# A change to a kernel

A Trainium2 kernel in raw Bass. Each change is traced through the code before it is run; then its result is given, and at the end why.

## The inputs

From the reference program:

~~~python
kernel_name = 'mk_hybrid_d1_jaxref_r8_817ec0'
~~~

The reference program's inputs, by name, type and shape:

~~~text
L0_attn_a_data: float32 [2, 512, 512]
L0_attn_a_mask: int32 [512, 512]
L0_attn_a_weight: float32 [512, 512]
L0_attn_a_bias: float32 [512]
L0_attn_b_in_proj_w: float32 [18560, 512]
L0_attn_b_conv_w: float32 [10240, 1, 4]
L0_attn_b_conv_b: float32 [10240]
L0_attn_b_dt_bias: float32 [128]
L0_attn_b_A_log: float32 [128]
L0_attn_b_D: float32 [128]
L0_attn_b_norm_w: float32 [8192]
L0_attn_b_out_proj_w: float32 [512, 8192]
L0_ffn_gate_w: int32 [512, 1792]
L0_ffn_gate_z: int32 [4, 1792]
L0_ffn_gate_s: float32 [4, 1792]
L0_ffn_up_w: int32 [512, 1792]
L0_ffn_up_z: int32 [4, 1792]
L0_ffn_up_s: float32 [4, 1792]
L0_ffn_down_w: int32 [1792, 512]
L0_ffn_down_z: int32 [14, 512]
L0_ffn_down_s: float32 [14, 512]
~~~

## The kernel

This version passes the check below. Parts that the changes do not touch are left out, as marked.

~~~python
from contextlib import ExitStack
import concourse.bass as bass
from concourse import mybir
# ... lines 4 to 10 stand in the diff
AX_X = mybir.AxisListType.X
B, S, D = 2, 512, 512
T = B * S // P
KT = D // P
# ... lines 15 to 19 left out
GU = 2 * KT * P
H, HD, NS, CS = 128, 64, 128, 128
G = 8
INNER = H * HD
CONV = INNER + 2 * G * NS
GATE_T, X_T, B_T, C_T, DT_T = 0, INNER // P, 2 * INNER // P, 2 * INNER // P + G, 2 * INNER // P + 2 * G
TAPS = 4
CPB = S // CS
HG = H // G
PAD = TAPS - 1
QG = HG // 2
PAIR = 2 * HD
JP = INNER // PAIR
K = B * JP
OFFC = CPB - 1
HALF = 4
# ... lines 36 to 42 stand in the diff
        def scope():
            inner = ExitStack()
            def sb(name, shape, dt=F32):
                return inner.enter_context(nc.sbuf_tensor(name, shape, dt))
            return inner, sb
        def banks(name):
            inner = ExitStack()
            return inner, [inner.enter_context(nc.psum_tensor(f"{name}{i}", [P, 512], F32)) for i in range(8)]
        banks_ctx, bank = banks("bank")
        ident = ctx.enter_context(nc.sbuf_tensor("ident", [P, P], F32))
        tri = ctx.enter_context(nc.sbuf_tensor("tri", [P, P], F32))
        ones = ctx.enter_context(nc.sbuf_tensor("ones", [P, P], F32))
# ... lines 55 to 87 left out
        def norm_center(wait, api, n, t):
# ... lines 89 to 91 left out
            api.tensor_scalar(n.xn[:, t % 2], n.x[:, t], n.mv[:, t, 0:1], n.rstd[:, t:t + 1],
                              ALU.subtract, ALU.mult).then_inc(n.xn_done, 1)
# ... lines 94 to 101 left out
        def norm_high(act, n, t):
            act.wait_ge(n.turned, t + 1)
            nc.scalar.activation(n.lnt[:, 0, :, t * P:(t + 1) * P],
                                 bank[4 + t % 4][:].rearrange("p (k c) -> p k c", k=KT),
                                 ACT.Copy).then_inc(n.hi_done, 1)
        def norm_low(dve, n, t):
            dve.wait_ge(n.hi_done, t + 1)
            nc.vector.tensor_tensor(n.lnt[:, 1, :, t * P:(t + 1) * P],
                                    bank[4 + t % 4][:].rearrange("p (k c) -> p k c", k=KT),
                                    n.lnt[:, 0, :, t * P:(t + 1) * P].bitcast(F32),
                                    ALU.subtract).then_inc(n.lo_done, 1)
        x_sb_ctx = ExitStack()
        xr = x_sb_ctx.enter_context(nc.sbuf_tensor("xr", [P, T, D], F32))
        ysq = x_sb_ctx.enter_context(nc.sbuf_tensor("ysq", [P, B * S], F32))
        eps_row = x_sb_ctx.enter_context(nc.sbuf_tensor("eps_row", [P, T], F32))
        class FfnTiles:
# ... lines 118 to 138 left out
            def load_gu(self, sp, p, j):
                def row(a):
                    return a[bass.ds(2 * p + j, 1)]
                sp.dma_start(self.gu_q[j][:], row(gu_w).rearrange("o p c -> p (o c)")).then_inc(self.gu_loaded[j], 16)
                sp.dma_start(self.gu_zr[j][:], row(gu_z).to_broadcast([P, GU])).then_inc(self.gu_loaded[j], 16)
                sp.dma_start(self.gu_sr[j][:], row(gu_s).to_broadcast([P, GU])).then_inc(self.gu_loaded[j], 16)
            def load_dn(self, sp, p, j):
                def row(a):
                    return a[bass.ds(2 * p + j, 1)]
                sp.dma_start(self.dn_q[:, j], row(dn_w).rearrange("o p c -> p (o c)")).then_inc(self.dn_loaded[j], 16)
                sp.dma_start(self.dn_zr[:, j], row(dn_z).to_broadcast([P, D])).then_inc(self.dn_loaded[j], 16)
                sp.dma_start(self.dn_sr[:, j], row(dn_s).to_broadcast([P, D])).then_inc(self.dn_loaded[j], 16)
        def ffn(name, tiles, dst, lead, also_load=None, also_after=None):
# ... lines 152 to 169 left out
            with nc.Block() as block:
# ... lines 171 to 186 left out
                def _(dve):
# ... lines 188 to 205 left out
                    def hidden(p, j, half):
# ... lines 207 to 212 left out
                        nc.vector.tensor_tensor(h[:, j, 1, half * TOK:(half + 1) * TOK], hf[:, half],
                                                h[:, j, 0, half * TOK:(half + 1) * TOK].bitcast(F32),
                                                ALU.subtract).then_inc(h_lo, 1)
# ... lines 216 to 257 left out
                def _(act):
                    def high_gu(p, j):
# ... lines 260 to 262 left out
                        nc.scalar.activation(gu[:, j, 0], gu_f[:], ACT.Copy).then_inc(gu_hi, 1)
                    def high_dn(p, j, first):
# ... lines 265 to 267 left out
                        nc.scalar.activation(dn[:, j, 0], dn_f[:], ACT.Copy).then_inc(dn_hi, 1)
# ... lines 269 to 294 left out
                def _(pe):
                    def body(p, last, first=False):
                        for j in range(2):
                            for half in range(2):
# ... lines 299 to 307 left out
                                for part, dst, done in ((0, g_bank, g_mm), (1, u_bank, u_mm)):
                                    for i, (k, (a, b)) in enumerate((k, ab) for k in range(KT) for ab in PASSES):
                                        c = (part * KT + k) * P
                                        mm = nc.tensor.matmul(dst[half][:], gu[:, j, b, c:c + P],
                                                              lnt[:, a, k, half * TOK:(half + 1) * TOK],
                                                              start=(i == 0), stop=(i == 3 * KT - 1))
                                    mm.then_inc(done, 1)
                        pe.wait_ge(dn_lo, 2 * p + 2)
                        for t in range(T):
# ... lines 317 to 320 left out
                            for i, (j, (a, b)) in enumerate((j, ab) for j in range(2) for ab in PASSES):
                                mm = nc.tensor.matmul(dn_bank[t % 4][:], h[:, j, a, t * P:(t + 1) * P], dn[:, j, b],
                                                      start=(i == 0), stop=(i == 5))
                            mm.then_inc(dn_mm, 1)
                    lead.tensor(pe, n)
                    body(0, False, True)
                    with pe.Fori(1, PAIRS - 1) as p:
                        body(p, False)
                    body(PAIRS - 1, True)
        NR, WR, WOR, OR = 2, 4, 2 * HALF - 1, 2 * HALF
# ... lines 331 to 344 stand in the diff
        d_col = sb("d_col", [P, JP])
        dtb_col = sb("dtb_col", [P, 1])
        m_stats = sb("m_stats", [P, T, 6])
        w_raw = sb("w_raw", [P, NR, KT * P])
        w_sb = sb("w_sb", [P, WR, 2, KT * P], F32R)
        m_w, m_stats_done = sem("m_weights_loaded"), sem("m_stats_done")
        w_loaded = [sem(f"w_loaded{j}") for j in range(NR)]
        def load_early(sp):
            sp.dma_start(cw[:], conv_w).then_inc(m_w, 16)
            sp.dma_start(cb[:], conv_b).then_inc(m_w, 16)
# ... lines 355 to 361 stand in the diff
            nc.vector.bn_stats(m_stats[:, t], xr[:, t]).then_inc(m_stats_done, 1)
        f1 = FfnTiles("f1", xr, False)
        na.lnt = f1.lnt
        scope_w, sb = scope()
        wa = sb("wa", [P, 2, KT, D], F32R)
        class Mixing:
# ... lines 368 to 371 left out
            mm, biased, res = sem("a_mm"), sem("a_biased"), sem("a_res")
            NB = D // BLK
            def sync(self, sp, tiles):
                x_tiles = x_in.rearrange("(t p) d -> p t d", p=P)
                sp.dma_start(mask_sb[:], mask_t).then_inc(self.mask_loaded, 16)
# ... lines 377 to 379 left out
                sp.dma_start(bias_sb[:], bias_a.to_broadcast([P, D])).then_inc(self.biased_in, 16)
# ... lines 381 to 383 left out
            def gpsimd(self, pool, n, low_gu):
                nc.gpsimd.memset(ident[:], 0.0).then_inc(consts_zero, 1)
# ... lines 386 to 405 left out
            def vector(self, dve, n, deq_gu):
# ... lines 407 to 425 left out
                for k in range(KT):
                    on = block_on[:, k * self.NB:(k + 1) * self.NB]
                    nc.vector.tensor_tensor(wa_raw[:, k].rearrange("p (n c) -> p n c", c=BLK),
                                            wa_raw[:, k].rearrange("p (n c) -> p n c", c=BLK),
                                            on.rearrange("p (m o) -> p m o", o=1).to_broadcast([P, self.NB, BLK]),
                                            ALU.mult).then_inc(self.masked, 1)
# ... lines 432 to 451 left out
                def feed(t):
                    dve.wait_ge(self.mm, t + 1)
# ... lines 454 to 468 left out
            def scalar(self, act, n, high_gu):
# ... lines 470 to 473 left out
                for k in range(KT):
                    act.wait_ge(self.masked, k + 1)
                    nc.scalar.activation(wa[:, 0, k], wa_raw[:, k], ACT.Copy).then_inc(self.hi, 1)
# ... lines 477 to 490 left out
            def mix(self, pe, t):
# ... lines 492 to 501 left out
                last.then_inc(self.mm, 1)
# ... lines 503 to 530 left out
        ffn("f1", f1, x_mid, Mixing(), load_early, mixer_stats)
        scope_w.close()
        f1.scope.close()
        acc = xr
        scope_s, sb = scope()
# ... lines 536 to 542 stand in the diff
        ARG = psum.enter_context(nc.psum_tensor("arg", [P, 2, S], F32))
        XT = psum.enter_context(nc.psum_tensor("xt", [P, S], F32))
        ST = psum.enter_context(nc.psum_tensor("st", [P, S], F32))
        YT = psum.enter_context(nc.psum_tensor("yt", [P, S], F32))
        xc = sb("xc", [P, 3, S])
        sz = sb("sz", [P, 3, S])
# ... lines 549 to 556 stand in the diff
        x_dec = sb("x_dec", [P, OFFC * PAIR])
        state = sb("state", [P, OFFC, PAIR])
        y = sb("y", [P, 2, S])
        scope_p, sbp = scope()
# ... lines 561 to 566 stand in the diff
        dt_h = sbp("dt_h", [P, B * S])
        a_dt = sbp("a_dt", [P, B, CPB * H])
        cum = sbp("cum", [P, T, CS])
# ... lines 570 to 577 stand in the diff
        wo_raw = sb("wo_raw", [P, 2, D])
        wo = sb("wo", [P, WOR, 2, D], F32R)
        ygs = sb("ygs", [P, OR, 2, S], F32R)
        scope_s.close()
        early.close()
        f2 = FfnTiles("f2", acc, True)
        e_x = sem("e_x_loaded")
# ... lines 585 to 608 stand in the diff
        yg_done, yg_hi, yg_lo = sem("yg_done"), sem("yg_hi"), sem("yg_lo")
        out_mm, acc_done = sem("out_mm"), sem("acc_done")
        NG = K // QG
        def need(eng, s, n):
            if n > 0:
                eng.wait_ge(s, n)
        def batch(k):
            return k // JP
        def pair(k):
            return k % JP
        def group(n):
            return n % G
        def bc_units(k):
            n, q = k // QG + 1, k % QG
# ... lines 623 to 632 left out
        RINGED = {}
# ... lines 634 to 656 left out
        RING_AT = sorted(RINGED, key=RINGED.get)
        def ring_bank(banked):
            return RING[RINGED[banked] % 3]
        def w_tile(unit):
            kind, i = unit
            if kind in "bc":
                return (B_T if kind == "b" else C_T) + group(i)
            return (X_T if kind == "x" else GATE_T) + pair(i)
        def unit_batch(unit):
            kind, i = unit
            return i // G if kind in "bc" else batch(i)
        def wo_of(k):
            return [k - 2] if 2 <= k <= K + 1 else []
        with nc.Block() as block:
            @block.sync
            def _(sp):
                def load_units(k):
                    for unit in units_of(k):
                        u = UNIT[unit]
                        if u < NR:
                            continue
                        sp.wait_ge(w_lo, u - NR + 1)
# ... lines 679 to 689 stand in the diff
                                 .rearrange("(o h) t -> o h t", o=1).to_broadcast([P, 2, OFFC * CS]))\
                        .then_inc(e_loaded[k % 2], 16)
# ... lines 692 to 707 stand in the diff
                    if k + 1 < K:
                        load_args(k + 1)
                    if k >= 1:
                        load_out(k - 1)
                sp.wait_ge(prj_mm, NU)
                f2.load_gu(sp, 0, 0)
                sp.dma_start(f2.x_end[:], x_mid.rearrange("(t p) d -> p t d", p=P)).then_inc(e_x, 16)
            @block.tensor
            def _(pe):
                def ring_free(banked):
                    at = RINGED[banked] - 3
                    if at < 0:
                        return
                    kind, i = RING_AT[at]
                    if kind in ("x", "b", "c"):
                        pe.wait_ge(conv_done, CONVED[kind, i] + 1)
                    elif kind == "z":
# ... lines 725 to 729 left out
                    else:
                        pe.wait_ge(acc_done, CPB * i[0] + i[1] + 1)
                def project(unit):
# ... lines 733 to 735 left out
                    for i, (k, (wp, xp)) in enumerate((k, ab) for k in range(KT) for ab in PASSES):
                        mm = nc.tensor.matmul(dst[:], w_sb[:, u % WR, wp, k * P:(k + 1) * P],
                                              lnt[:, xp, k, b * S:(b + 1) * S],
                                              start=(i == 0), stop=(i == 3 * KT - 1))
                    mm.then_inc(prj_mm, 1)
                def gram(n):
# ... lines 742 to 744 left out
                    for c in range(CPB):
                        mm = nc.tensor.matmul(dst[:, c * CS:(c + 1) * CS], bc[:, n % 2, 0, c * CS:(c + 1) * CS],
                                              bc[:, n % 2, 1, c * CS:(c + 1) * CS], start=True, stop=True)
                    mm.then_inc(gram_mm, 1)
                    ring_free(("btok", n))
                    dst = ring_bank(("btok", n))
                    for c in range(OFFC):
# ... lines 752 to 766 stand in the diff
                        pe.wait_ge(decq_done, B)
                    need(pe, xdec_done, k)
                    need(pe, xdt_done, k)
                    for c in range(CPB):
                        mm = nc.tensor.transpose(XT[:, c * CS:(c + 1) * CS], xc[:, k % 3, c * CS:(c + 1) * CS],
                                                 ident[:])
                    mm.then_inc(xt_mm, 1)
                def states(k):
                    pe.wait_ge(xdec_done, k + 1)
                    pe.wait_ge(btok_done, k // QG + 1)
                    if k == 0:
                        pe.wait_ge(last_done, B)
                    need(pe, st_done, k)
                    for c in range(OFFC):
                        mm = nc.tensor.matmul(ST[:, c * PAIR:(c + 1) * PAIR],
                                              b_tok[:, k // QG % 2, c * NS:(c + 1) * NS],
                                              x_dec[:, c * PAIR:(c + 1) * PAIR], start=True, stop=True)
                    mm.then_inc(st_mm, 1)
                def outputs(k):
                    pe.wait_ge(em_done, k + 1)
# ... lines 787 to 790 left out
                    for c in range(CPB):
                        for h in range(2):
                            at = (2 * c + h) * HD
                            mm = nc.tensor.matmul(YT[h * HD:(h + 1) * HD, c * CS:(c + 1) * CS],
# ... lines 795 to 798 left out
                        for h in range(2):
                            mm = nc.tensor.matmul(YT[h * HD:(h + 1) * HD, c * CS:(c + 1) * CS],
# ... lines 801 to 803 left out
                    mm.then_inc(yt_mm, 1)
                def project_out(i, t):
# ... lines 806 to 809 left out
                    for m, (j, (yp, wp)) in enumerate((j, ab) for j in range(HALF * i, HALF * (i + 1))
                                                      for ab in PASSES):
                        mm = nc.tensor.matmul(dst[:], ygs[:, j % OR, yp, t * P:(t + 1) * P], wo[:, j % WOR, wp],
                                              start=(m == 0), stop=(m == 3 * HALF - 1))
                    mm.then_inc(out_mm, 1)
                def turn_norm(t):
# ... lines 816 to 818 left out
                    for k in range(KT):
                        mm = nc.tensor.transpose(LN_BANK[t][:, k * P:(k + 1) * P], m_xn[:, t % 4, k * P:(k + 1) * P],
                                                 ident[:])
                    mm.then_inc(m_turned, 1)
                def project_dt(b):
                    pe.wait_ge(m_lo, 4 * b + 4)
                    pe.wait_ge(wdt_lo, 1)
                    for i, (k, (wp, xp)) in enumerate((k, ab) for k in range(KT) for ab in PASSES):
                        mm = nc.tensor.matmul(ARG[:, b], wdt[:, wp, k * P:(k + 1) * P], lnt[:, xp, k, b * S:(b + 1) * S],
                                              start=(i == 0), stop=(i == 3 * KT - 1))
                    mm.then_inc(dt_mm, 1)
                def turn_dt():
                    pe.wait_ge(dt_done, 1)
                    for b in range(B):
                        for c in range(CPB):
                            at = b * S + c * CS
                            mm = nc.tensor.transpose((XT, ST)[b][:, c * H:(c + 1) * H], dt_h[:, at:at + CS], ident[:])
                        mm.then_inc(dtt_mm, 1)
                def cumulate():
                    for b in range(B):
                        pe.wait_ge(adt_done, b + 1)
                        for c in range(CPB):
# ... lines 841 to 846 stand in the diff
                    for b in range(B):
                        nc.tensor.matmul((ST, YT)[b][:], ones[:],
                                         pre[:, b * S:(b + 1) * S],
                                         start=True, stop=True).then_inc(last_mm, 1)
                def turn_dec():
                    pe.wait_ge(dec_done, 1)
                    for b in range(B):
                        need(pe, decq_done, b)
                        for c in range(CPB):
                            at = b * S + c * CS
                            mm = nc.tensor.transpose(XT[:, c * H:(c + 1) * H], dec_h[:, at:at + CS],
                                                     ident[:])
                        mm.then_inc(dect_mm, 1)
# ... lines 860 to 866 left out
                project(("c", 0))
                project(("x", 0))
                turn_dt()
# ... lines 870 to 875 stand in the diff
                for k in range(STEPS):
                    if 0 < k < K - 1:
                        project(("x", k + 1))
# ... lines 879 to 885 stand in the diff
                    if k + 1 < K:
                        project(("z", k + 1))
                    if k < K:
# ... lines 889 to 894 left out
            def _(act):
                def w_high(unit):
                    u = UNIT[unit]
                    act.wait_ge(w_loaded[u % NR], 16 * (u // NR + 1))
                    need(act, prj_mm, u - WR + 1)
                    nc.scalar.activation(w_sb[:, u % WR, 0], w_raw[:, u % NR], ACT.Copy).then_inc(w_hi, 1)
                def tap(unit):
                    kind, i = unit
# ... lines 903 to 907 left out
                    else:
                        need(act, ce_done, QG * (i - 1))
                        dst = bc[:, i % 2, "bc".index(kind)]
                    nc.scalar.activation(dst, ring_bank(unit)[:], ACT.Identity, bias=cb[:, tile:tile + 1],
                                         scale=cw[:, tile, PAD:PAD + 1]).then_inc(tap_done, 1)
# ... lines 913 to 915 left out
                def activate_z(k):
                    act.wait_ge(prj_mm, UNIT["z", k] + 1)
                    need(act, yg_lo, k - 2)
                    nc.scalar.activation(sz[:, k % 3], ring_bank(("z", k))[:], ACT.Silu).then_inc(silu_z, 1)
                def activate_bc(n):
                    act.wait_ge(conv_done, CONVED["c", n] + 1)
                    part = bc[:, n % 2].rearrange("p i t -> p (i t)")
                    nc.scalar.activation(part, part, ACT.Silu).then_inc(silu_bc, 1)
                def copy_btok(n):
                    act.wait_ge(btok_mm, n + 1)
                    need(act, st_mm, QG * (n - 1))
# ... lines 927 to 937 stand in the diff
                def y_high(k):
                    act.wait_ge(yg_done, k + 1)
                    if k >= OR:
                        act.wait_ge(out_mm, CPB * ((k - OR) // HALF + 1))
                    nc.scalar.activation(ygs[:, k % OR, 0], sz[:, k % 3], ACT.Copy).then_inc(yg_hi, 1)
                def wo_high(j):
                    act.wait_ge(wo_loaded[j % 2], 16 * (j // 2 + 1))
                    if j >= WOR:
                        act.wait_ge(out_mm, CPB * ((j - WOR) // HALF + 1))
                    nc.scalar.activation(wo[:, j % WOR, 0], wo_raw[:, j % 2], ACT.Copy).then_inc(wo_hi, 1)
                def norm_high(t):
# ... lines 949 to 959 stand in the diff
                        w_high(("c", 0))
                act.wait_ge(a_in, 16)
                nc.scalar.activation(a_neg[:], a_neg[:], ACT.Exp).then_inc(softplus, 1)
                w_high(("x", 0))
                act.wait_ge(pre_done, B + 1)
# ... lines 965 to 970 stand in the diff
                w_high(("x", 1))
                tap(("x", 0))
                for b in range(B):
# ... lines 974 to 988 stand in the diff
                activate_bc(0)
                activate_x(0)
# ... lines 991 to 997 stand in the diff
                    for unit in ahead[0:1]:
                        w_high(unit)
                    for j in wo_of(k):
                        wo_high(j)
                    if 0 < k < K - 1:
# ... lines 1003 to 1005 left out
                    if k < K:
# ... lines 1007 to 1009 left out
                    if 1 <= k <= K:
                        y_high(k - 1)
                        square(k - 1)
                    if k + 1 < K:
# ... lines 1014 to 1022 left out
            def _(dve):
                def conv(unit):
                    kind, i = unit
# ... lines 1026 to 1037 left out
                def mask_gram(n):
                    dve.wait_ge(gram_mm, n + 1)
                    nc.vector.tensor_tensor(
# ... lines 1041 to 1043 left out
                        ALU.mult).then_inc(gt_done, 1)
                def by_head(a, n):
                    return a.rearrange("p c (h o) -> p (c h) o", o=1).to_broadcast([P, n, HD])
                def scale_x(k):
                    dve.wait_ge(xt_mm, k + 1)
                    if k == 0:
                        dve.wait_ge(adt_done, 2 * B)
                        dve.wait_ge(decq_done, B)
                    need(dve, st_mm, k)
                    nc.vector.tensor_tensor(x_dec[:].rearrange("p (m q) -> p m q", q=HD),
                                            XT[:, 0:OFFC * PAIR].rearrange("p (m q) -> p m q", q=HD),
                                            by_head(dec_q[:, k, 0:OFFC], 2 * OFFC), ALU.mult)\
                        .then_inc(xdec_done, 1)
                    need(dve, yt_mm, k)
                    nc.vector.tensor_tensor(x_dt[:].rearrange("p (m q) -> p m q", q=HD),
                                            XT[:].rearrange("p (m q) -> p m q", q=HD),
                                            by_head(dt_q[:, k], 2 * CPB), ALU.mult).then_inc(xdt_done, 1)
                def carry(k):
                    dve.wait_ge(st_mm, k + 1)
                    if k == 0:
                        dve.wait_ge(last_done, B)
                    need(dve, yt_mm, k)
                    nc.vector.tensor_copy(state[:, 0], ST[:, 0:PAIR]).then_inc(st_part, 1)
                    for c in range(1, OFFC):
                        dve.wait_ge(st_part, (2 * OFFC - 2) * k + 2 * c - 1)
                        for h in range(2):
                            at = 2 * pair(k) + h
                            last = c == OFFC - 1 and h == 1
# ... lines 1072 to 1078 stand in the diff
                def decay_c(k):
                    dve.wait_ge(e_loaded[k % 2], 16 * (k // 2 + 1))
                    dve.wait_ge(silu_bc, k // QG + 1)
                    c_off = bc[:, k // QG % 2, 1, CS:S]
                    nc.vector.tensor_tensor(ce[:, k % 2], ce[:, k % 2],
                                            c_off.rearrange("p (o t) -> p o t", o=1)
                                            .to_broadcast([P, 2, OFFC * CS]), ALU.mult).then_inc(ce_done, 1)
                def mask_em(k):
# ... lines 1087 to 1096 stand in the diff
                    need(dve, ysq_done, k - 1)
                    nc.vector.scalar_tensor_tensor(out=y[:, k % 2], in0=xc[:, k % 3], scalar=d_col[:, j:j + 1],
                                                   in1=YT[:], op0=ALU.mult, op1=ALU.add).then_inc(y_done, 1)
                    dve.wait_ge(y_done, k + 1)
                    dve.wait_ge(silu_z, k + 1)
                    nc.vector.scalar_tensor_tensor(out=sz[:, k % 3], in0=y[:, k % 2],
                                                   scalar=nw[:, j:j + 1], in1=sz[:, k % 3],
                                                   op0=ALU.mult, op1=ALU.mult).then_inc(yg_done, 1)
                def y_low(k):
                    dve.wait_ge(yg_hi, k + 1)
                    nc.vector.tensor_tensor(ygs[:, k % OR, 1], sz[:, k % 3], ygs[:, k % OR, 0].bitcast(F32), ALU.subtract).then_inc(yg_lo, 1)
                def accumulate(i, t):
                    at = batch(HALF * i) * CPB + t
                    dve.wait_ge(out_mm, CPB * i + t + 1)
                    if i > 0:
                        dve.wait_ge(acc_done, CPB * (i - 1) + t + 1)
                    if HALF * i % JP == 0:
                        nc.vector.tensor_copy(acc[:, at], ring_bank(("out", (i, t)))[:]).then_inc(acc_done, 1)
# ... lines 1115 to 1117 left out
                def norm_low(t):
                    dve.wait_ge(m_hi, t + 1)
                    nc.vector.tensor_tensor(lnt[:, 1, :, t * P:(t + 1) * P],
                                            LN_BANK[t][:].rearrange("p (k c) -> p k c", k=KT),
                                            lnt[:, 0, :, t * P:(t + 1) * P].bitcast(F32), ALU.subtract).then_inc(m_lo, 1)
# ... lines 1123 to 1130 left out
                for t in range(T):
                    if t >= 4:
                        dve.wait_ge(m_turned, t - 3)
                    nc.vector.tensor_scalar(m_xn[:, t % 4], xr[:, t], m_mv[:, t, 0:1], m_rstd[:, t:t + 1],
                                            ALU.subtract, ALU.mult).then_inc(m_xn_done, 1)
# ... lines 1136 to 1143 left out
                dve.wait_ge(pre_done, B)
# ... lines 1145 to 1150 left out
                for b in range(B):
                    dve.wait_ge(dtt_mm, b + 1)
                    nc.vector.scalar_tensor_tensor(
                        out=a_dt[:, b].rearrange("p (c h) -> p c h", h=H),
                        in0=(XT, ST)[b][:].rearrange("p (c h) -> p c h", h=H), scalar=-1.0,
                        in1=a_neg[:].rearrange("p (o h) -> p o h", o=1).to_broadcast([P, CPB, H]),
                        op0=ALU.mult, op1=ALU.mult).then_inc(adt_done, 1)
                for b in range(B):
                    nc.vector.tensor_copy(dt_q[:, b * JP:(b + 1) * JP],
                                          (XT, ST)[b][:].rearrange("p (c j h) -> p j c h", c=CPB, h=2)).then_inc(adt_done, 1)
                conv(("c", 0))
                dve.wait_ge(cum_done, B)
# ... lines 1163 to 1173 stand in the diff
                    nc.vector.tensor_copy(dec_q[:, b * JP:(b + 1) * JP],
                                          XT[:].rearrange("p (c j h) -> p j c h", c=CPB, h=2)).then_inc(decq_done, 1)
                for k in range(STEPS + 1):
                    if 2 <= k <= K + 1:
# ... lines 1178 to 1180 left out
                    if k < K:
                        decay_c(k)
                    if k + 1 < K:
                        conv(("x", k + 1))
                    if k < K:
# ... lines 1186 to 1188 left out
                    if 1 <= k <= K:
                        gate(k - 1)
                    if k < K:
# ... lines 1192 to 1196 left out
            def _(pool):
                def w_low(unit):
                    u = UNIT[unit]
                    pool.wait_ge(w_hi, u + 1)
                    nc.gpsimd.tensor_tensor(w_sb[:, u % WR, 1], w_raw[:, u % NR], w_sb[:, u % WR, 0].bitcast(F32),
                                            ALU.subtract).then_inc(w_lo, 1)
                def wo_low(j):
                    pool.wait_ge(wo_hi, j + 1)
                    nc.gpsimd.tensor_tensor(wo[:, j % WOR, 1], wo_raw[:, j % 2], wo[:, j % WOR, 0].bitcast(F32),
                                            ALU.subtract).then_inc(wo_lo, 1)
                def sum_squares(k):
                    part = ysq[:, batch(k) * S:(batch(k) + 1) * S]
                    pool.wait_ge(y2_done, k + 1)
                    need(pool, ysq_done, k)
                    if pair(k) == 0:
# ... lines 1212 to 1228 stand in the diff
                w_low(("x", 1))
                pool.wait_ge(cum_exp, 1)
                pool.wait_ge(dt_done, 1)
# ... lines 1232 to 1238 stand in the diff
                for k in range(STEPS):
                    ahead = units_of(k + 1)
                    for unit in ahead[0:1]:
                        w_low(unit)
                    for j in wo_of(k):
                        wo_low(j)
                    for unit in ahead[1:2]:
                        w_low(unit)
                    if 1 <= k <= K:
                        sum_squares(k - 1)
                    for unit in ahead[2:]:
                        w_low(unit)
        psum.close()
        banks_ctx, bank = banks("bank_e")
        class Ending:
# ... lines 1254 to 1266 left out
            def vector(self, dve, n, deq_gu):
# ... lines 1268 to 1275 left out
                def feed(t):
                    nc.vector.scalar_tensor_tensor(out=acc[:, t], in0=acc[:, t], scalar=eps_row[:, t:t + 1],
                                                   in1=f2.x_end[:, t], op0=ALU.mult, op1=ALU.add).then_inc(self.done, 1)
# ... lines 1279 to 1300 left out
            def tensor(self, pe, n):
                for t in range(T):
                    mm = nc.tensor.matmul(bank[0][:, t:t + 1], ysq[:, t * P:(t + 1) * P], ones[:, 0:1],
                                          start=True, stop=True)
                mm.then_inc(self.ssq_mm, 1)
# ... lines 1306 to 1315 left out
def kernel(**inputs):
# ... lines 1317 to 1330 left out
    arrays = {
# ... lines 1332 to 1335 left out
        "w_in": tiles(get("attn_b_in_proj_w").T, P),
        "conv_w": np.ascontiguousarray(get("attn_b_conv_w").reshape(CONV // P, P, TAPS).transpose(1, 0, 2)),
        "conv_b": np.ascontiguousarray(get("attn_b_conv_b").reshape(CONV // P, P).T),
        "dt_bias": get("attn_b_dt_bias").reshape(1, H),
        "a_log": get("attn_b_A_log").reshape(1, H),
        "d_res": np.ascontiguousarray(np.repeat(get("attn_b_D"), HD).reshape(INNER // P, P).T),
        "norm_w": np.ascontiguousarray(get("attn_b_norm_w").reshape(INNER // P, P).T),
        "w_out": np.ascontiguousarray(get("attn_b_out_proj_w").T).reshape(INNER // P, P, D),
        "gu_w": np.concatenate([tiles(get("ffn_gate_w"), P), tiles(get("ffn_up_w"), P)], axis=2),
        "gu_z": np.concatenate([groups(get("ffn_gate_z"), P), groups(get("ffn_up_z"), P)], axis=1),
        "gu_s": np.concatenate([groups(get("ffn_gate_s"), P), groups(get("ffn_up_s"), P)], axis=1),
        "dn_w": get("ffn_down_w").reshape(IT, P, D),
        "dn_z": get("ffn_down_z"),
        "dn_s": get("ffn_down_s"),
    }
    nc = bacc.Bacc("TRN2", target_bir_lowering=False, num_devices=1)
    args = {n: nc.dram_tensor(n, a.shape, mybir.dt.from_np(a.dtype), kind="ExternalInput").ap()
# ... lines 1353 to 1360 stand in the diff
~~~

## The check

Each version is built for the chip and then run in the instruction-level simulator with its race detector on. The run must end, and the outputs must be finite and agree with the reference within bounds. A version can fail by a data race, a semaphore race, a deadlock, NaN or inf, wrong values, a read of memory that it has not written, or a refusal by the build. The simulator fills memory that was never written with NaN and refuses most reads of bytes that still belong to an earlier tile.

## Change 1, to the kernel above

~~~diff
--- before.py
+++ after.py
@@ -4,7 +4,6 @@
 P = 128
 F32 = mybir.dt.float32
 F32R = mybir.dt.float32r
-BF16 = mybir.dt.bfloat16
 I32 = mybir.dt.int32
 ALU = mybir.AluOpType
 ACT = mybir.ActivationFunctionType
@@ -36,7 +35,7 @@
 TPS = CPB // HALF
 PASSES = ((0, 0), (0, 1), (1, 0))
 def build(nc, x_in, mask_t, wa_t, bias_a, w_in, conv_w, conv_b, dt_bias, a_log, d_res, norm_w, w_out,
-          gu_w, gu_z, gu_s, dn_w, dn_z, dn_s, x_mid, e_t, a_parts, out):
+          gu_w, gu_z, gu_s, dn_w, dn_z, dn_s, x_mid, e_t, a_t, out):
     with ExitStack() as ctx:
         def sem(name):
             return ctx.enter_context(nc.semaphore(name))
@@ -331,14 +330,13 @@
         scope_a, sb = scope()
         na = Norm("na", sb, xr)
         blocks = sb("blocks", [P, P])
-        mask_sb = sb("mask_sb", [P, KT, D], I32)
         wa_raw = sb("wa_raw", [P, KT, D])
         bias_sb = sb("bias_sb", [P, D])
         rowsum = sb("rowsum", [P, KT * (D // BLK)])
         block_on = sb("block_on", [P, KT * (D // BLK)])
+        mask_sb = sb("mask_sb", [P, KT, D], I32)
         scope_a.close()
         early, sb = scope()
-        wdt_raw = sb("wdt_raw", [P, KT * P])
         cw = sb("cw", [P, CONV // P, TAPS])
         cb = sb("cb", [P, CONV // P])
         nw = sb("nw", [P, JP])
@@ -355,7 +353,6 @@
             sp.dma_start(nw[:], norm_w).then_inc(m_w, 16)
             sp.dma_start(d_col[:], d_res).then_inc(m_w, 16)
             sp.dma_start(dtb_col[:], dt_bias.rearrange("o h -> h o")).then_inc(m_w, 16)
-            sp.dma_start(wdt_raw[:], w_in[DT_T]).then_inc(m_w, 16)
             sp.dma_start(w_raw[:, 0], w_in[B_T]).then_inc(w_loaded[0], 16)
             sp.dma_start(w_raw[:, 1], w_in[C_T]).then_inc(w_loaded[1], 16)
         def mixer_stats(t):
@@ -536,7 +533,8 @@
         lnt = sb("m_lnt", [P, 2, KT, T * P], F32R)
         dt_q = sb("dt_q", [P, K, CPB, 2])
         dec_q = sb("dec_q", [P, K, CPB, 2])
-        e_last = sb("e_last", [P, T, H])
+        neg_q = sb("neg_q", [P, K, CPB, 2])
+        e_last = sb("e_last", [P, B * (OFFC - 1), H])
         banks_ctx.close()
         psum = ExitStack()
         RING = [psum.enter_context(nc.psum_tensor(f"ring{i}", [P, 512], F32)) for i in range(3)]
@@ -549,8 +547,7 @@
         bc = sb("bc", [P, 2, 2, S])
         gt = sb("gt", [P, 2, S])
         b_tok = sb("b_tok", [P, 2, OFFC * NS])
-        a_left = sb("a_left", [P, 2, 2, S], BF16)
-        a_right = sb("a_right", [P, 2, 2, S], BF16)
+        a_row = sb("a_row", [P, 2, 2, S])
         ce = sb("ce", [P, 2, 2, OFFC * CS])
         em = sb("em", [P, 2, S])
         x_dt = sb("x_dt", [P, S])
@@ -561,6 +558,7 @@
         m_mv = sbp("m_mv", [P, T, 2])
         m_rstd = sbp("m_rstd", [P, T])
         m_xn = sbp("m_xn", [P, 4, D])
+        wdt_raw = sbp("wdt_raw", [P, KT * P])
         wdt = sbp("wdt", [P, 2, KT * P], F32R)
         pre = sbp("pre", [P, B * S])
         low = sbp("low", [P, B * S])
@@ -570,8 +568,6 @@
         diff = sbp("diff", [P, T, CS])
         dec_h = sbp("dec_h", [P, B * S])
         e_cum = sbp("e_cum", [P, B * S])
-        rest = sbp("rest", [P, B * S])
-        parts = sbp("parts", [P, 3, B * S], BF16)
         e_end = sbp("e_end", [P, T])
         a_neg = sbp("a_neg", [P, H])
         scope_p.close()
@@ -585,24 +581,23 @@
         LN_BANK = [XT, ST, YT] + RING + [XT, ST]
         m_root = sem("m_root")
         m_xn_done, m_turned, m_hi, m_lo = sem("m_xn_done"), sem("m_turned"), sem("m_hi"), sem("m_lo")
-        a_in, wdt_hi, wdt_lo = sem("a_log_loaded"), sem("wdt_hi"), sem("wdt_lo")
+        a_in, wdt_loaded, wdt_hi, wdt_lo = sem("a_log_loaded"), sem("wdt_loaded"), sem("wdt_hi"), sem("wdt_lo")
         dt_mm, pre_done = sem("dt_mm"), sem("pre_done")
         softplus, dt_done, dtt_mm = sem("softplus"), sem("dt_done"), sem("dtt_mm")
         adt_done, cum_mm, cum_done = sem("adt_done"), sem("cum_mm"), sem("cum_done")
         diff_done, cum_exp, dec_done = sem("diff_done"), sem("cum_exp"), sem("dec_done")
         dect_mm, decq_done = sem("dect_mm"), sem("decq_done")
         diag_done, last_mm, last_done = sem("diag_done"), sem("last_mm"), sem("last_done")
-        parts_done, rest_done = sem("parts_done"), sem("rest_done")
+        cumt_mm, negq_done = sem("cumt_mm"), sem("negq_done")
         scratch_stored = sem("scratch_stored")
         wo_loaded = [sem(f"wo_loaded{j}") for j in range(2)]
         a_loaded = [sem(f"a_loaded{j}") for j in range(2)]
         e_loaded = [sem(f"e_loaded{j}") for j in range(2)]
-        a_zero, a_ones = sem("a_zero"), sem("a_ones")
         w_hi, w_lo, wo_hi, wo_lo = sem("w_hi"), sem("w_lo"), sem("wo_hi"), sem("wo_lo")
         prj_mm, tap_done, conv_part, conv_done = sem("prj_mm"), sem("tap_done"), sem("conv_part"), sem("conv_done")
         silu_x, silu_z, silu_bc = sem("silu_x"), sem("silu_z"), sem("silu_bc")
         gram_mm, btok_mm, gt_done, btok_done = sem("gram_mm"), sem("btok_mm"), sem("gt_done"), sem("btok_done")
-        arg_mm, arg_clamped, exp_done, em_done = sem("arg_mm"), sem("arg_clamped"), sem("exp_done"), sem("em_done")
+        exp_done, em_done = sem("exp_done"), sem("em_done")
         xt_mm, xdt_done, xdec_done = sem("xt_mm"), sem("xdt_done"), sem("xdec_done")
         st_mm, st_part, st_done, ce_done = sem("st_mm"), sem("st_part"), sem("st_done"), sem("ce_done")
         yt_mm, y_done, y2_done, ysq_done = sem("yt_mm"), sem("y_done"), sem("y2_done"), sem("ysq_done")
@@ -679,11 +674,9 @@
                         sp.dma_start(w_raw[:, u % NR], w_in[w_tile(unit)]).then_inc(w_loaded[u % NR], 16)
                 def load_args(k):
                     b, h = batch(k), 2 * pair(k)
-                    sp.wait_ge(a_ones, 4)
-                    need(sp, arg_mm, k - 1)
-                    sp.dma_start(a_right[0:3, k % 2], a_parts[0:3, h:h + 2, b * S:(b + 1) * S])\
-                        .then_inc(a_loaded[k % 2], 16)
-                    sp.dma_start(a_left[32:35, k % 2], a_parts[0:3, h:h + 2, b * S:(b + 1) * S])\
+                    need(sp, exp_done, k - 1)
+                    sp.dma_start(a_row[:, k % 2], a_t[h:h + 2, b * S:(b + 1) * S]
+                                 .rearrange("(o h) t -> o h t", o=1).to_broadcast([P, 2, S]))\
                         .then_inc(a_loaded[k % 2], 16)
                     need(sp, yt_mm, k - 1)
                     sp.dma_start(ce[:, k % 2], e_t[h:h + 2, b * S + CS:(b + 1) * S]
@@ -692,16 +685,15 @@
                 def load_out(j):
                     need(sp, wo_lo, j - 1)
                     sp.dma_start(wo_raw[:, j % 2], w_out[pair(j)]).then_inc(wo_loaded[j % 2], 16)
+                sp.dma_start(wdt_raw[:], w_in[DT_T]).then_inc(wdt_loaded, 16)
                 sp.dma_start(a_neg[:], a_log.to_broadcast([P, H])).then_inc(a_in, 16)
                 load_units(-1)
                 load_units(0)
-                for i in range(3):
-                    if i == 2:
-                        sp.wait_ge(cum_exp, 3)
-                        sp.dma_start(e_t, e_cum[:]).then_inc(scratch_stored, 16)
-                    sp.wait_ge(parts_done, i + 1)
-                    sp.dma_start(a_parts[i], parts[:, i]).then_inc(scratch_stored, 16)
-                sp.wait_ge(scratch_stored, 16 * 4)
+                sp.wait_ge(cum_done, B)
+                sp.dma_start(a_t, cum[:].rearrange("p c l -> p (c l)")).then_inc(scratch_stored, 16)
+                sp.wait_ge(cum_exp, 2)
+                sp.dma_start(e_t, e_cum[:]).then_inc(scratch_stored, 16)
+                sp.wait_ge(scratch_stored, 16 * 2)
                 load_args(0)
                 for k in range(K + 1):
                     load_units(k + 1)
@@ -752,15 +744,6 @@
                         mm = nc.tensor.transpose(dst[:, c * CS:(c + 1) * CS], bc[:, n % 2, 0, c * CS:(c + 1) * CS],
                                                  ident[:])
                     mm.then_inc(btok_mm, 1)
-                def arguments(k):
-                    pe.wait_ge(a_loaded[k % 2], 32 * (k // 2 + 1))
-                    need(pe, em_done, k)
-                    for h in range(2):
-                        for c in range(CPB):
-                            mm = nc.tensor.matmul(ARG[:, h, c * CS:(c + 1) * CS],
-                                                  a_left[:, k % 2, h, c * CS:(c + 1) * CS],
-                                                  a_right[:, k % 2, h, c * CS:(c + 1) * CS], start=True, stop=True)
-                    mm.then_inc(arg_mm, 1)
                 def turn_x(k):
                     pe.wait_ge(silu_x, k + 1)
                     if k == 0:
@@ -841,6 +824,12 @@
                             mm = nc.tensor.matmul(ARG[:, b, c * CS:(c + 1) * CS], a_dt[:, b, c * H:(c + 1) * H], tri[:],
                                                   start=True, stop=True)
                         mm.then_inc(cum_mm, 1)
+                def turn_cum():
+                    pe.wait_ge(cum_done, B)
+                    for b in range(B):
+                        for c in range(CPB):
+                            mm = nc.tensor.transpose(ARG[:, b, c * H:(c + 1) * H], cum[:, b * CPB + c], ident[:])
+                        mm.then_inc(cumt_mm, 1)
                 def spread_last():
                     pe.wait_ge(diag_done, 1)
                     pe.wait_ge(adt_done, 2 * B)
@@ -870,6 +859,7 @@
                 project(("z", 0))
                 cumulate()
                 project(("x", 1))
+                turn_cum()
                 gram(0)
                 spread_last()
                 turn_dec()
@@ -879,7 +869,6 @@
                     if 1 <= k <= K:
                         outputs(k - 1)
                     if k < K:
-                        arguments(k)
                         turn_x(k)
                     for n in gram_in(k):
                         gram(n)
@@ -927,11 +916,16 @@
                     nc.scalar.activation(b_tok[:, n % 2], ring_bank(("btok", n))[:, 0:OFFC * NS], ACT.Copy)\
                         .then_inc(btok_done, 1)
                 def exponent(k):
-                    act.wait_ge(arg_mm, k + 1)
-                    part = ARG[:].rearrange("p h t -> p (h t)")
-                    nc.scalar.activation(part, part, ACT.Relu, scale=-1.0).then_inc(arg_clamped, 1)
-                    act.wait_ge(arg_clamped, k + 1)
-                    nc.scalar.activation(part, part, ACT.Exp, scale=-1.0).then_inc(exp_done, 1)
+                    act.wait_ge(a_loaded[k % 2], 16 * (k // 2 + 1))
+                    if k == 0:
+                        act.wait_ge(negq_done, B)
+                    need(act, em_done, k)
+                    for h in range(2):
+                        for c in range(CPB):
+                            e = nc.scalar.activation(ARG[:, h, c * CS:(c + 1) * CS],
+                                                     a_row[:, k % 2, h, c * CS:(c + 1) * CS], ACT.Exp,
+                                                     bias=neg_q[:, k, c, h:h + 1])
+                    e.then_inc(exp_done, 1)
                 def square(k):
                     act.wait_ge(yg_done, k + 1)
                     nc.scalar.activation(y[:, k % 2], y[:, k % 2], ACT.Square).then_inc(y2_done, 1)
@@ -949,11 +943,11 @@
                     act.wait_ge(m_turned, t + 1)
                     nc.scalar.activation(lnt[:, 0, :, t * P:(t + 1) * P],
                                          LN_BANK[t][:].rearrange("p (k c) -> p k c", k=KT), ACT.Copy).then_inc(m_hi, 1)
-                act.wait_ge(m_w, 96)
-                nc.scalar.activation(wdt[:, 0], wdt_raw[:], ACT.Copy).then_inc(wdt_hi, 1)
                 act.wait_ge(m_stats_done, 2 * T + 1)
                 nc.scalar.activation(m_rstd[:], m_rstd[:], ACT.Sqrt).then_inc(m_root, 1)
                 w_high(("b", 0))
+                act.wait_ge(wdt_loaded, 16)
+                nc.scalar.activation(wdt[:, 0], wdt_raw[:], ACT.Copy).then_inc(wdt_hi, 1)
                 for t in range(T):
                     norm_high(t)
                     if t == 1:
@@ -965,6 +959,7 @@
                 nc.scalar.activation(low[:], low[:], ACT.Exp).then_inc(softplus, 1)
                 act.wait_ge(softplus, 2)
                 nc.scalar.activation(low[:], low[:], ACT.Ln, bias=1.0).then_inc(softplus, 1)
+                act.wait_ge(m_w, 16 * 5)
                 tap(("b", 0))
                 w_high(("z", 0))
                 tap(("c", 0))
@@ -974,15 +969,10 @@
                     act.wait_ge(cum_mm, b + 1)
                     nc.scalar.activation(cum[:, b * CPB:(b + 1) * CPB].rearrange("p c l -> p (c l)"), ARG[:, b], ACT.Copy)                        .then_inc(cum_done, 1)
                 act.wait_ge(cum_done, B)
-                nc.scalar.activation(parts[:, 0], cum[:].rearrange("p c l -> p (c l)"), ACT.Copy).then_inc(parts_done, 1)
                 nc.scalar.activation(e_end[:], cum[:, :, CS - 1], ACT.Exp).then_inc(cum_exp, 1)
+                nc.scalar.activation(e_cum[:], cum[:].rearrange("p c l -> p (c l)"), ACT.Exp).then_inc(cum_exp, 1)
                 act.wait_ge(diff_done, 1)
                 nc.scalar.activation(diff[:], diff[:], ACT.Exp).then_inc(cum_exp, 1)
-                act.wait_ge(rest_done, 1)
-                nc.scalar.activation(parts[:, 1], rest[:], ACT.Copy).then_inc(parts_done, 1)
-                nc.scalar.activation(e_cum[:], cum[:].rearrange("p c l -> p (c l)"), ACT.Exp).then_inc(cum_exp, 1)
-                act.wait_ge(rest_done, 2)
-                nc.scalar.activation(parts[:, 2], rest[:], ACT.Copy).then_inc(parts_done, 1)
                 tap(("x", 1))
                 w_high(("z", 1))
                 activate_z(0)
@@ -991,7 +981,8 @@
                 copy_btok(0)
                 for b in range(B):
                     act.wait_ge(last_mm, b + 1)
-                    nc.scalar.activation(e_last[:, b * CPB:(b + 1) * CPB].rearrange("p c h -> p (c h)"), (ST, YT)[b][:],
+                    nc.scalar.activation(e_last[:, b * (OFFC - 1):(b + 1) * (OFFC - 1)].rearrange("p c h -> p (c h)"),
+                                         (ST, YT)[b][:, H:OFFC * H],
                                          ACT.Copy).then_inc(last_done, 1)
                 for k in range(STEPS):
                     ahead = units_of(k + 1)
@@ -1072,7 +1063,7 @@
                             nc.vector.scalar_tensor_tensor(
                                 out=state[:, c, h * HD:(h + 1) * HD],
                                 in0=state[:, c - 1, h * HD:(h + 1) * HD],
-                                scalar=e_last[:, batch(k) * CPB + c, at:at + 1],
+                                scalar=e_last[:, batch(k) * (OFFC - 1) + c - 1, at:at + 1],
                                 in1=ST[:, c * PAIR + h * HD:c * PAIR + (h + 1) * HD],
                                 op0=ALU.mult, op1=ALU.add)\
                                 .then_inc(st_done if last else st_part, 1)
@@ -1087,10 +1078,10 @@
                     dve.wait_ge(exp_done, k + 1)
                     dve.wait_ge(gt_done, k // QG + 1)
                     need(dve, yt_mm, k)
-                    nc.vector.tensor_tensor(
-                        em[:], ARG[:],
-                        gt[:, k // QG % 2].rearrange("p (o t) -> p o t", o=1).to_broadcast([P, 2, S]),
-                        ALU.mult).then_inc(em_done, 1)
+                    nc.vector.scalar_tensor_tensor(
+                        out=em[:], in0=ARG[:], scalar=1.0,
+                        in1=gt[:, k // QG % 2].rearrange("p (o t) -> p o t", o=1).to_broadcast([P, 2, S]),
+                        op0=ALU.min, op1=ALU.mult).then_inc(em_done, 1)
                 def gate(k):
                     j = pair(k)
                     dve.wait_ge(yt_mm, k + 1)
@@ -1163,11 +1154,11 @@
                 nc.vector.tensor_tensor(diff[:], cum[:, :, CS - 1:CS].to_broadcast([P, T, CS]), cum[:],
                                         ALU.subtract).then_inc(diff_done, 1)
                 conv(("x", 0))
-                dve.wait_ge(parts_done, 1)
-                nc.vector.tensor_tensor(rest[:], cum[:].rearrange("p c l -> p (c l)"), parts[:, 0], ALU.subtract)                    .then_inc(rest_done, 1)
-                dve.wait_ge(parts_done, 2)
-                dve.wait_ge(rest_done, 1)
-                nc.vector.tensor_tensor(rest[:], rest[:], parts[:, 1], ALU.subtract).then_inc(rest_done, 1)
+                for b in range(B):
+                    dve.wait_ge(cumt_mm, b + 1)
+                    nc.vector.tensor_scalar(neg_q[:, b * JP:(b + 1) * JP],
+                                            ARG[:, b].rearrange("p (c j h) -> p j c h", c=CPB, h=2),
+                                            -1.0, None, ALU.mult).then_inc(negq_done, 1)
                 mask_gram(0)
                 for b in range(B):
                     dve.wait_ge(dect_mm, b + 1)
@@ -1212,17 +1203,9 @@
                         nc.gpsimd.tensor_copy(part, y[:, k % 2]).then_inc(ysq_done, 1)
                     else:
                         nc.gpsimd.tensor_tensor(part, part, y[:, k % 2], ALU.add).then_inc(ysq_done, 1)
-                nc.gpsimd.memset(a_left[:].bitcast(F32), 0.0).then_inc(a_zero, 1)
-                nc.gpsimd.memset(a_right[:].bitcast(F32), 0.0).then_inc(a_zero, 1)
-                pool.wait_ge(a_zero, 2)
-                for j in range(2):
-                    nc.gpsimd.memset(a_left[0:3, j], 1.0).then_inc(a_ones, 1)
-                    pool.wait_ge(a_ones, 2 * j + 1)
-                    nc.gpsimd.memset(a_right[32:35, j], -1.0).then_inc(a_ones, 1)
-                    pool.wait_ge(a_ones, 2 * j + 2)
+                w_low(("b", 0))
                 pool.wait_ge(wdt_hi, 1)
                 nc.gpsimd.tensor_tensor(wdt[:, 1], wdt_raw[:], wdt[:, 0].bitcast(F32), ALU.subtract).then_inc(wdt_lo, 1)
-                w_low(("b", 0))
                 w_low(("c", 0))
                 w_low(("x", 0))
                 w_low(("z", 0))
@@ -1232,7 +1215,7 @@
                 nc.gpsimd.tensor_tensor(pre[:].rearrange("p (c h) -> p c h", h=H), ident[:].rearrange("p (o h) -> p o h", o=1).to_broadcast([P, T, H]),
                                         e_end[:].rearrange("p (c o) -> p c o", o=1).to_broadcast([P, T, H]),
                                         ALU.mult).then_inc(diag_done, 1)
-                pool.wait_ge(cum_exp, 2)
+                pool.wait_ge(cum_exp, 3)
                 nc.gpsimd.tensor_tensor(dec_h[:], diff[:].rearrange("p c l -> p (c l)"), dt_h[:], ALU.mult)\
                     .then_inc(dec_done, 1)
                 w_low(("z", 1))
@@ -1353,8 +1336,8 @@
             for n, a in arrays.items()}
     x_mid = nc.dram_tensor("x_mid", (B * S, D), F32, kind="Internal").ap()
     e_t = nc.dram_tensor("e_t", (H, B * S), F32, kind="Internal").ap()
-    a_parts = nc.dram_tensor("a_parts", (3, H, B * S), BF16, kind="Internal").ap()
+    a_t = nc.dram_tensor("a_t", (H, B * S), F32, kind="Internal").ap()
     out = nc.dram_tensor("out", (B * S, D), F32, kind="ExternalOutput").ap()
-    build(nc, **args, x_mid=x_mid, e_t=e_t, a_parts=a_parts, out=out)
+    build(nc, **args, x_mid=x_mid, e_t=e_t, a_t=a_t, out=out)
     r = run_bass_kernel_spmd(nc, [arrays], core_ids=[0])
     return r.results[0]["out"].reshape(B, S, D)
~~~

### Trace

1. Hunks in diff order.
- BF16 goes; `a_parts` becomes `a_t`.
- `mask_sb` moves to the end of `scope_a`. `wdt_raw` leaves `early` for `scope_p`, and its DMA leaves `m_w` for `wdt_loaded`.
- `neg_q` is added, `e_last` shrinks, and `a_left`/`a_right` become `a_row`. `rest` and `parts` go.
- Semaphores: `cumt_mm`, `negq_done` and `wdt_loaded` come; `parts_done`, `rest_done`, `a_zero`, `a_ones`, `arg_mm`, `arg_clamped` go.
- SP: `load_args` broadcasts `a_t`; two scratch stores replace four.
- PE: `arguments` goes and `turn_cum` comes.
- ACT: `exponent` becomes eight biased Exps from SBUF into ARG. The wdt copy, the `m_w` wait and the `cum_exp` order move.
- DVE: `carry` index, `mask_em` with a min, and `neg_q` in place of `rest`.
- Pool: memsets go, `w_low(("b", 0))` moves up, and the `cum_exp` wait becomes 3.

2. Does the new formula give the same values? `turn_cum` transposes `cum[:, b * CPB + c]` into `ARG[:, b, c * H:(c + 1) * H]`, so partition m holds cum of step m for each head. The view `"p (c j h) -> p j c h"` with c=4, j=64, h=2 covers 512 columns and matches `neg_q[:, b*64:(b+1)*64]`, shape [128,64,4,2]. `a_row` holds cum at step t for heads 2j and 2j+1. Exp gives exp(cum_t − cum_m), as the old matmul and Exp did for t≥m. First trip k=0: heads 0,1, batch 0. k=64: heads 0,1 and columns 512..1023. k=127: heads 126,127, batch 1. All are in bounds.

3. Can the missing clamp produce a bad value? For t<m the exponent is positive and may reach inf. `op0=ALU.min` with 1.0 turns that into 1, and the causal mask in `gt` makes it 0. For t≥m it is at most 1 anyway. Inf times 0 never forms, because min comes first. Whether an intermediate inf in ARG occurs depends on inputs that are not printed; nothing printed makes it a NaN.

4. Operands. ACT writes fp32 to PSUM from SBUF with an fp32 [P,1] bias: legal. `scalar_tensor_tensor` has one PSUM input and one SBUF input: legal. `tensor_scalar(..., -1.0, None, ALU.mult)` follows the argument order in `norm_center`. `turn_cum` uses fp32 transposes, 128 columns each, within one bank per b.

5. ARG order at the start. `cumulate` writes ARG, ACT copies it with `cum_done` to 2, PE waits `cum_done` B and overwrites. `cumt_mm` releases DVE, and `negq_done` 2 releases ACT's first Exp. Each bank handover has a wait. Steady state: `need(act, em_done, k)`, then Exp, `exp_done` k+1, then DVE. Only the last of eight Exps increments; the Trainium skill's PSUM page gives the ScalarE queue as strict FIFO, so the last covers the others. PE no longer touches ARG in the loop.

6. `a_row` slots. Load k waits `exp_done` ≥ k−1, meaning exponent(k−2) finished. For k=2 that is 1; for k=127 it is 126. Each slot semaphore rises 16 per load: k=0 waits 16, k=2 waits 32, k=127 waits 1024. The next load on a slot is issued only after the former one was consumed, so fills cannot mix.

7. Scratch. `a_t` is stored after `cum_done` 2, and `e_t` after `cum_exp` 2, where the ACT order is now `e_end`, `e_cum`, `diff`. Pool takes `e_end` at 1 and `diff` at 3. SP waits 32 for the two DMAs before any load. Both reads close there.

8. `e_last`. Rows are 2*(3−1)=4, and the source `[:, H:OFFC * H]` is 256 columns, c=1 and 2. `carry` reads batch*2+c−1: 0,1 for batch 0 and 2,3 for batch 1. Values match the old c=1,2.

9. Deadlock in the prologue? PE reaches `turn_cum` after `project(("x", 1))`, which needs the second ring tile freed; DVE runs `conv(("c", 0))` before `cum_done`. DVE then does `diff` and `conv(("x", 0))` before waiting `cumt_mm`. ACT waits `diff_done`, already reachable. Pool's `w_low(("x", 1))` precedes its `cum_exp` waits. ACT's `w_high(("b", 0))` precedes the wdt copy, matching Pool's order. In the loop, exponent(k) needs mask_em(k−1), fed by PE outputs(k−2), independent of ACT's trip k. No cycle appears.

10. Addresses. `early` falls 2048 to about 22.8 KB; `scope_a` is roughly 24 KB, depending on BLK and Norm, which are not printed. `neg_q` adds 4096 and `e_last` gives back 2048, so the peak of early plus `scope_s` is unchanged. In `scope_p`, `cum` spans about 30816..34912 and `ygs` slot 0 starts at 32768. Its writer y_high(0) follows exponent(0), hence `negq_done` and `a_loaded`, which follow both the PE and DMA reads of `cum`. `wdt_raw` at about 8288 lies under `wo` slot 1, written at k=3, long after `wdt_lo` fed `dt_mm`. `f2` tiles overlay early and `scope_s` at shifted offsets; `FfnTiles` is not printed, so no claim is made.

11. Waits removed with the old wdt copy. `act.wait_ge(m_w, 96)` used to precede `wdt_hi`, hence `dt_mm`. Now five DMAs total 80, and the wait of 80 sits before `tap`. `cw` and `cb` are first used there; `nw` and `d_col` come after. `dtb_col` goes into `pre`, which is ready before that wait. Is its read covered? The `pre` lines on DVE and any `m_w` wait there are left out. A hidden wait of 80 would serve. This stays open, not shown as a fault.

12. Weighing. No printed line yields a certain failure. The riskiest new access is ACT writing ARG where PE and DVE worked, closed by `act.wait_ge(negq_done, B)` and `need(act, em_done, k)`. Residual risks are the `dtb_col` ordering, shifted overlays and an inf under the min. The forecast is a pass, with a race on `dtb_col` as the main alternative.

Verdict before the run: it passes the check (chance of passing: 66 in 100).

### Result

The version produced NaN or inf.

~~~text
NonfiniteError: dt.float32@a_row_set+512:[[2048, 128], [1, 128]]_acted has 148 nonfinite elements, 0.9033203125%
~~~

## Trying a fix

The message names an activation on `a_row`: offset 512 in rows of 2048 elements is slot 0, `h` = 1, `c` = 0, and 148 of the 128 × 128 results are nonfinite, or 0.9033 percent. In `exponent` each Exp receives cum_t − cum_m. Above the causal diagonal, where t < m, that is positive, and large enough here to overflow fp32. The change dropped the Relu before Exp and put `op0=ALU.min` in `mask_em`, which acts only after the Exp result has been refused. Step 3 took that min as sufficient. The argument has to be limited to at most zero before Exp. Relu with `scale=-1.0` and bias +cum_m gives max(cum_m − cum_t, 0); Exp with `scale=-1.0` then stays at most 1. `neg_q` must therefore hold +cum. The broadcast row and per-step bias remain.

~~~diff
--- before.py
+++ after.py
@@ -598,5 +598,5 @@
         silu_x, silu_z, silu_bc = sem("silu_x"), sem("silu_z"), sem("silu_bc")
         gram_mm, btok_mm, gt_done, btok_done = sem("gram_mm"), sem("btok_mm"), sem("gt_done"), sem("btok_done")
-        exp_done, em_done = sem("exp_done"), sem("em_done")
+        arg_clamped, exp_done, em_done = sem("arg_clamped"), sem("exp_done"), sem("em_done")
         xt_mm, xdt_done, xdec_done = sem("xt_mm"), sem("xdt_done"), sem("xdec_done")
         st_mm, st_part, st_done, ce_done = sem("st_mm"), sem("st_part"), sem("st_done"), sem("ce_done")
@@ -923,8 +923,10 @@
                     for h in range(2):
                         for c in range(CPB):
-                            e = nc.scalar.activation(ARG[:, h, c * CS:(c + 1) * CS],
-                                                     a_row[:, k % 2, h, c * CS:(c + 1) * CS], ACT.Exp,
-                                                     bias=neg_q[:, k, c, h:h + 1])
-                    e.then_inc(exp_done, 1)
+                            nc.scalar.activation(ARG[:, h, c * CS:(c + 1) * CS],
+                                                 a_row[:, k % 2, h, c * CS:(c + 1) * CS], ACT.Relu,
+                                                 bias=neg_q[:, k, c, h:h + 1], scale=-1.0).then_inc(arg_clamped, 1)
+                    act.wait_ge(arg_clamped, 2 * CPB * (k + 1))
+                    part = ARG[:].rearrange("p h t -> p (h t)")
+                    nc.scalar.activation(part, part, ACT.Exp, scale=-1.0).then_inc(exp_done, 1)
                 def square(k):
                     act.wait_ge(yg_done, k + 1)
@@ -1159,5 +1161,5 @@
                     nc.vector.tensor_scalar(neg_q[:, b * JP:(b + 1) * JP],
                                             ARG[:, b].rearrange("p (c j h) -> p j c h", c=CPB, h=2),
-                                            -1.0, None, ALU.mult).then_inc(negq_done, 1)
+                                            1.0, None, ALU.mult).then_inc(negq_done, 1)
                 mask_gram(0)
                 for b in range(B):
~~~

Every Exp argument in `exponent` is now zero or negative, so no result there can overflow, and the causal half keeps its value. Eight Relus raise `arg_clamped` per trip, and the wait of 8 * (k + 1) orders the Exp over `ARG` after all of them. `exp_done` still covers the reads of `a_row`, so slot reuse holds. No memory is added, only one semaphore. The shifted overlays remain as a risk that the first fault may have hidden. Chance of passing: 82 in 100.

The patched version passed the check.

The run confirms that bounding the argument before Exp removes the overflow, and no second fault showed; the patched version was not run on a chip. The patch cures the fault and keeps the broadcast row and the bias. It gives up the single pass: Relu and a second instruction over `ARG` return. The name `neg_q` now misleads, since it holds +cum. The `op0=ALU.min` in `mask_em` is redundant.

## Why change 1 failed

The rule comes from the run: the checker refused the Exp's own result, so a bound in a later instruction is too late. The check's wording says only that NaN or inf is a failure. The decay sum falls with t, and fp32 exp is inf once its argument passes about 88.7. Before the change, `ACT.Relu, scale=-1.0` on ARG bounded the argument ahead of the Exp.

On a chip (not run) the later min should turn inf, or a large finite saturation value, into 1 before the mask multiplies. Likely only the checker objects. The Trainium skill's ScalarE page gives +Inf→+Inf for exp; the input here is a large finite number, and its result on a chip was not measured.

The trace in hindsight. Step 3 went wrong. It reached the exact place, "For t<m the exponent is positive and may reach inf", then closed it with "min comes first". It assumed that only a NaN, or an inf surviving to the output, counts.

The removed lines show the changed order before any run. The input values are not printed, so the size of the overflow was not certain. Still, a sum of up to 127 negative decay steps over a chunk, with a clamp present both before and after the change, made it probable.

Step 12 listed the inf only as a residual and ranked a possible `dtb_col` race above it. The patched version leaves the `m_w` lines as they were and passed with the race detector on, so the runs do not support that suspicion. The counts in steps 6, 8 and 10 for `a_row`, `e_last` and `neg_q` hold.

To carry over. When a change moves a clamp from an exponential's argument to its result, check the largest argument of the masked elements too: the checker here refused the activation's own result, so a later min or mask did not help.
